# A change to a kernel

A Trainium2 kernel in raw Bass. Each change is traced through the code before it is run; then its result is given, and at the end why.

## The inputs

From the reference program:

~~~python
kernel_name = 'mk_flamingo_gated_d2_seqx_r4_22df6d'
~~~

The reference program's inputs, by name, type and shape:

~~~text
x: float32 [4, 512, 512]
ctx_2048: float32 [4, 1601, 512]
mask_BxS2_bk0: bool [4, 1601]
g_xattn: float32 [2]
g_ffn: float32 [2]
L0_ffn_w_up: float32 [1024, 512]
L0_ffn_w_down: float32 [512, 1024]
L1_ffn_weight1: bfloat16 [1408, 512]
L1_ffn_weight2: bfloat16 [1408, 512]
L1_ffn_weight3: bfloat16 [512, 1408]
~~~

## The kernel

This version passes the check below. Parts that the changes do not touch are left out, as marked.

~~~python
from contextlib import ExitStack
import numpy as np
import concourse.bass as bass
from concourse import mybir
# ... lines 5 to 10 stand in the diff
AX = mybir.AxisListType
P = 128
B, S, D = 4, 512, 512
M = 1601
ST = S // P
DC = D // P
MC = (M + P - 1) // P
ML = M - (MC - 1) * P
EPS = 1e-5
class Steps:
    def __init__(self, eng, sem, i=0, per=0):
        self.eng, self.sem, self.i, self.per, self.n = eng, sem, i, per, 0
    def did(self, ins):
        self.n += 1
        return ins.then_inc(self.sem, 1)
    def settle(self):
        self.eng.wait_ge(self.sem, self.i * self.per + self.n)
    def link(self, ins):
        self.did(ins)
        self.settle()
    def close(self):
# ... lines 32 to 44 stand in the diff
    return nc.vector.scalar_tensor_tensor(ve, work[:, 3, :], 0.25, work[:, 4, :], ALU.mult, ALU.add)
MOMENTS = 6
def cross_attention_0(nc, shared, x_dram, ctx_dram, mask_dram, raw_dram, weights_dram):
    X, ident, gates = shared["X"], shared["ident"], shared["gates"]
    with ExitStack() as stack:
        def sb(name, shape, dt=F32):
            return stack.enter_context(nc.sbuf_tensor(name, shape, dt))
        def ps(name, shape):
            return stack.enter_context(nc.psum_tensor(name, shape, F32))
        def sem(name):
            return stack.enter_context(nc.semaphore(name))
        PIECE = (M + 3) // 4
        MP = 4 * PIECE
        SCALE = float(D) ** -0.5
# ... lines 59 to 89 left out
        xn = sb("a_xn", [P, ST, D])
        xnT = sb("a_xnT", [P, DC, S])
        prob = [sb(f"a_prob{j}", [P, MP]) for j in range(2)]
        probT = sb("a_probT", [P, MC, P])
        early = xnT[:].rearrange("p c s -> p (c s)").bitcast(U8)
# ... lines 95 to 106 left out
        stats = sb("a_stats", [P, ST, 6])
        work = sb("a_work", [P, 5, ST])
        mean = sb("a_mean", [P, ST])
        ve = sb("a_ve", [P, ST])
        rstd = sb("a_rstd", [P, ST])
        nhalf = sb("a_nhalf", [P, ST])
        valid = sb("a_valid", [P, B])
        gv = sb("a_gv", [P, B])
        nmax = sb("a_nmax", [P, 2])
# ... lines 116 to 121 left out
        O = [ps(f"a_o{j}", [P, 512]) for j in range(2)]
# ... lines 123 to 143 left out
        consts_ready = sem("a_consts_ready")
        var_ready = sem("a_var_ready")
        rstd_ready = sem("a_rstd_ready")
        xn_ready = sem("a_xn_ready")
        tp_full = sem("a_tp_full")
        tp_copied = [sem("a_tp0_copied_by_act"), sem("a_tp1_copied_by_dve")]
        scores_ready = sem("a_scores_ready")
        max_ready = sem("a_max_ready")
        exp_done = sem("a_exp_done")
# ... lines 153 to 160 left out
        UNITS = 2 * (ST + MC + ST * 4)
        HALF = UNITS // 2
        def units():
            out = []
            for j in range(2):
                out += [("x", j, t) for t in range(ST)] + [("c", j, c) for c in range(MC)]
                for t in range(ST):
                    out += [("p", j, t, g) for g in range(4)]
            return out
# ... lines 170 to 199 left out
            def load(b, j):
                src = ctx_dram[bass.ds(b, 1), :, :]
                sp.dma_start(C[j][:, 0:MC - 1, :],
                             src[:, 0:(MC - 1) * P, :].rearrange("o (c p) d -> p (o c) d", p=P)).then_inc(ctx_loaded[j], 16)
                sp.dma_start(C[j][0:ML, MC - 1, :],
                             src[:, (MC - 1) * P:M, :].rearrange("o p d -> p (o d)")).then_inc(ctx_loaded[j], 16)
# ... lines 206 to 358 left out
                    def copy(unit):
                        n = order[unit]
                        if n % 2 == 0:
                            return
                        dve.wait_ge(tp_full, i * UNITS + n + 1)
                        dst, src = copy_out(unit, n)
                        nc.vector.tensor_copy(dst, src).then_inc(tp_copied[1], 1)
# ... lines 366 to 409 left out
                    def copy(unit):
                        n = order[unit]
                        if n % 2 == 1:
                            return
                        act.wait_ge(tp_full, i * UNITS + n + 1)
                        dst, src = copy_out(unit, n)
                        nc.scalar.copy(dst, src).then_inc(tp_copied[0], 1)
# ... lines 417 to 493 left out
def ffn_0(nc, shared, wu_dram, wd_dram, had_dram):
    X, ident, ident_bf, gates = shared["X"], shared["ident"], shared["ident_bf"], shared["gates"]
    with ExitStack() as stack:
        def sb(name, shape, dt=F32):
            return stack.enter_context(nc.sbuf_tensor(name, shape, dt))
        def ps(name, shape):
            return stack.enter_context(nc.psum_tensor(name, shape, F32))
        def sem(name):
            return stack.enter_context(nc.semaphore(name))
        I = wu_dram.shape[0]
# ... lines 504 to 514 left out
        had = sb("b_had", [P, P])
# ... lines 516 to 520 left out
        nhalf = sb("b_nhalf", [P, ST])
        stats = sb("b_stats", [P, ST, 6])
        work = sb("b_work", [P, 5, ST])
        mean = sb("b_mean", [P, ST])
        ve = sb("b_ve", [P, ST])
        rstd = sb("b_rstd", [P, ST])
        xn = sb("b_xn", [P, ST, D])
# ... lines 528 to 549 left out
        consts_ready = sem("b_consts_ready")
# ... lines 551 to 553 left out
        var_ready = sem("b_var_ready")
        rstd_ready = sem("b_rstd_ready")
        xn_ready = sem("b_xn_ready")
# ... lines 557 to 567 left out
        x_added = sem("b_x_added")
# ... lines 569 to 577 left out
            def pairs(ap):
                ap = ap.rearrange("p (n h k) -> p n h k", h=2, k=half)
                return ap[:, :, 0, :], ap[:, :, 1, :]
# ... lines 581 to 600 left out
            def rsqrt(b):
                pool.wait_ge(var_ready, b + 1)
                nc.gpsimd.tensor_tensor(rstd[:], ve[:], nhalf[:], ALU.pow).then_inc(rstd_ready, 1)
# ... lines 604 to 750 left out
        def _(pe):
# ... lines 752 to 764 left out
            def batch(b, more):
                def transposes(stage, t):
# ... lines 767 to 783 left out
                    last.then_inc(t_full, 1)
                def products(stage, t):
# ... lines 786 to 797 left out
                    elif stage == 2:
                        for c in range(IC):
                            last = nc.tensor.matmul(y[:, c * P:(c + 1) * P], ggT[:, t, c, :], had[:], start=True, stop=True)
                    else:
                        for c in range(IC):
                            last = nc.tensor.matmul(y[:, 0:D], hqT[:, t, c, :], wdT[:, c, :], start=c == 0, stop=c == IC - 1)
                    last.then_inc(y_full, 1)
                for stage in range(4):
                    for t in range(ST + 1):
                        if t < ST:
                            transposes(stage, t)
# ... lines 809 to 816 stand in the diff
        def ps(name, shape):
            return stack.enter_context(nc.psum_tensor(name, shape, F32))
        def sem(name):
            return stack.enter_context(nc.semaphore(name))
        H, CH = 4, 32
# ... lines 822 to 1180 stand in the diff
    with ExitStack() as stack:
        def sb(name, shape, dt=F32):
            return stack.enter_context(nc.sbuf_tensor(name, shape, dt))
        def ps(name, shape):
            return stack.enter_context(nc.psum_tensor(name, shape, F32))
        def sem(name):
            return stack.enter_context(nc.semaphore(name))
        W = weights_dram.shape[2]
# ... lines 1189 to 1193 left out
        nhalf = sb("d_nhalf", [P, ST])
        stats = sb("d_stats", [P, ST, 6])
        work = sb("d_work", [P, 5, ST])
        xmean = sb("d_xmean", [P, ST])
        ve = sb("d_ve", [P, ST])
        rstd = sb("d_rstd", [P, ST])
        xn = sb("d_xn", [P, ST, D])
# ... lines 1201 to 1205 left out
        U = [ps(f"d_u{j}", [P, 2, 512]) for j in range(2)]
        O = [ps(f"d_o{t}", [P, 512]) for t in range(ST)]
        w_loaded = [sem(f"d_w{k}_loaded") for k in range(3)]
        consts_ready = sem("d_consts_ready")
        wt_full = sem("d_wt_full")
        wt_copied = sem("d_wt_copied")
        var_ready = sem("d_var_ready")
        rstd_ready = sem("d_rstd_ready")
        xn_ready = sem("d_xn_ready")
        unit_full = sem("d_unit_full")
        act_done = sem("d_act_done")
        unit_read = sem("d_unit_read")
        h_ready = sem("d_h_ready")
        out_ready = sem("d_out_ready")
        x_added = sem("d_x_added")
        ln_steps = sem("d_ln_steps")
        h_steps = sem("d_h_steps")
        UNITS = ST + FC
        LN_STEPS, H_STEPS = ST + MOMENTS, 3
        tiles = [FC, FC, DC]
        def slot(n):
            return n % 2 if n < ST else (n - ST + 1) % 2
# ... lines 1228 to 1314 left out
        def _(pe):
# ... lines 1316 to 1325 left out
            def turn_x(b):
                for t in range(ST):
# ... lines 1328 to 1331 left out
                    last.then_inc(unit_full, 1)
            def up(b, f):
                n = ST + f
                pe.wait_ge(unit_read, b * UNITS + n + (2 if f == 0 else 1))
# ... lines 1336 to 1340 left out
                last.then_inc(unit_full, 1)
            turn_x(0)
            up(0, 0)
            def batch(b, more):
                for f in range(FC):
# ... lines 1346 to 1350 left out
                    pe.wait_ge(h_ready, b * FC + f + 1)
                    for t in range(ST):
                        if f == 0:
                            pe.wait_ge(x_added, b * ST + t + 1)
                        for part in range(3):
                            last = nc.tensor.matmul(O[t][:], hp[part][:, f, t * P:(t + 1) * P], w3T[:, f, :],
                                                    start=f == 0 and part == 0, stop=f == FC - 1 and part == 2)
# ... lines 1358 to 1364 stand in the diff
        ident_bf = stack.enter_context(nc.sbuf_tensor("ident_bf", [P, P], BF16))
        ident_f16 = stack.enter_context(nc.sbuf_tensor("ident_f16", [P, P], F16))
        gates = stack.enter_context(nc.sbuf_tensor("gates", [P, 4], F32))
        graw = stack.enter_context(nc.sbuf_tensor("gates_raw", [P, 4], F32))
        def sem(name):
            return stack.enter_context(nc.semaphore(name))
        gates_loaded, gates_ready, ident_ready, id_steps, stored = (
            sem(n) for n in ("gates_loaded", "gates_ready", "ident_ready", "ident_steps", "stored"))
        shared = dict(X=X, ident=ident, ident_bf=ident_bf, ident_f16=ident_f16, gates=gates, gates_ready=gates_ready, ident_ready=ident_ready)
        weights = nc.dram_tensor("weights_back", [3, P, w1.shape[0] * w1.shape[1] // P], BF16).ap()
        with nc.Block() as block:
            @block.sync
            def _(sp):
                sp.dma_start(graw[:, 0:2], g_xattn.rearrange("(o n) -> o n", o=1).broadcast_to([P, 2])).then_inc(gates_loaded, 16)
                sp.dma_start(graw[:, 2:4], g_ffn.rearrange("(o n) -> o n", o=1).broadcast_to([P, 2])).then_inc(gates_loaded, 16)
            @block.scalar
            def _(act):
                act.wait_ge(gates_loaded, 32)
                nc.scalar.activation(gates[:], graw[:], ACT.Tanh).then_inc(gates_ready, 1)
            @block.gpsimd
            def _(pool):
                steps = Steps(pool, id_steps)
                for eye in (ident, ident_bf, ident_f16):
                    steps.did(pool.memset(eye[:], 0.0))
                steps.settle()
                for eye in (ident, ident_bf, ident_f16):
                    steps.did(pool.affine_select(out=eye[:], in_=eye[:], compare_op=ALU.not_equal, fill=1.0, base=0,
                                                 pattern=[[-1, P]], channel_multiplier=1))
                steps.settle()
                pool.sem_inc(ident_ready, 1)
        if "A" in stages:
            cross_attention_0(nc, shared, x, ctx, mask, (w1, w2, w3), weights)
# ... lines 1397 to 1403 stand in the diff
            @block.sync
            def _(sp):
                for b in range(B):
                    sp.dma_start(out[b].rearrange("(t p) d -> p t d", p=P), X[:, b * ST:(b + 1) * ST, :]).then_inc(stored, 16)
                sp.wait_ge(stored, 16 * B)
def hadamard(n):
    h = np.ones((1, 1), np.float32)
    while h.shape[0] < n:
        h = np.block([[h, h], [h, -h]])
    return np.ascontiguousarray(h)
_INS = ["x", "ctx_2048", "mask_BxS2_bk0", "g_xattn", "g_ffn", "L0_ffn_w_up", "L0_ffn_w_down",
        "L1_ffn_weight1", "L1_ffn_weight2", "L1_ffn_weight3"]
def kernel(**inputs):
    import concourse.bacc as bacc
# ... lines 1418 to 1425 stand in the diff
    program(nc, *args)
    result = run_bass_kernel_spmd(nc, [arrays], core_ids=[0])
    return result.results[0]["out_x"]
~~~

## The check

Each version is built for the chip and then run in the instruction-level simulator with its race detector on. The run must end, and the outputs must be finite and agree with the reference within bounds. A version can fail by a data race, a semaphore race, a deadlock, NaN or inf, wrong values, a read of memory that it has not written, or a refusal by the build. The simulator fills memory that was never written with NaN and refuses most reads of bytes that still belong to an earlier tile.

## Change 1, to the kernel above

~~~diff
--- before.py
+++ after.py
@@ -5,6 +5,7 @@
 F32 = mybir.dt.float32
 BF16 = mybir.dt.bfloat16
 F16 = mybir.dt.float16
+F32R = mybir.dt.float32r
 U8 = mybir.dt.uint8
 ALU = mybir.AluOpType
 ACT = mybir.ActivationFunctionType
@@ -32,13 +33,13 @@
         assert self.n == self.per, (self.sem, self.n, self.per)
 NF4 = [-1.0, -0.6953125, -0.5234375, -0.39453125, -0.28515625, -0.1845703125, -0.09130859375, 0.0, 0.07958984375, 0.1611328125, 0.24609375, 0.337890625, 0.44140625, 0.5625, 0.72265625, 1.0]
 NF4_UP_TO = [-0.84765625, -0.609375, -0.458984375, -0.33984375, -0.2353515625, -0.138671875, -0.045654296875, 0.039794921875, 0.1201171875, 0.203125, 0.291015625, 0.388671875, 0.5, 0.640625, 0.859375]
-def moments(nc, steps, stats, work, mean, ve):
+def moments(nc, steps, stats, work, mean, ve, half=0.5):
     even, odd = stats[:, :, 1], stats[:, :, 4]
     steps.did(nc.vector.tensor_tensor(work[:, 0, :], even, odd, ALU.add))
     steps.did(nc.vector.tensor_tensor(work[:, 1, :], even, odd, ALU.subtract))
     steps.did(nc.vector.tensor_tensor(work[:, 2, :], stats[:, :, 2], stats[:, :, 5], ALU.add))
     steps.settle()
-    steps.did(nc.vector.tensor_scalar(mean, work[:, 0, :], 0.5, None, ALU.mult))
+    steps.did(nc.vector.tensor_scalar(mean, work[:, 0, :], half, None, ALU.mult))
     steps.did(nc.vector.tensor_tensor(work[:, 3, :], work[:, 1, :], work[:, 1, :], ALU.mult))
     steps.did(nc.vector.tensor_scalar(work[:, 4, :], work[:, 2, :], 1.0 / D, EPS, ALU.mult, ALU.add))
     steps.settle()
@@ -809,8 +810,8 @@
                         if t > 0:
                             products(stage, t - 1)
             batches(pe, batch)
-def cross_attention_1(nc, shared, ctx_dram):
-    X, ident, ident_bf, gates = shared["X"], shared["ident"], shared["ident_bf"], shared["gates"]
+def cross_attention_1(nc, shared, keys_dram, values_dram):
+    X, ident, gates = shared["X"], shared["ident"], shared["gates"]
     with ExitStack() as stack:
         def sb(name, shape, dt=F32):
             return stack.enter_context(nc.sbuf_tensor(name, shape, dt))
@@ -822,359 +823,387 @@
         G = B * ST
         SCALE = float(CH) ** -0.5
         TB = D // P
-        PIECE = (M + 3) // 4
+        MK = keys_dram.shape[2]
+        PIECE = 402
+        STARTS = [0, 400, 800, MK - PIECE]
         KM = 3 * CH
         KA = KM + 2
-        TOP = 2.0 ** 14
-        SUMMED = 9
         RING = 4
-        EXPS, CHUNKS = 2 * MC, MC
-        FROM, TO = .08, .93
-        APART = int(1 * D)
+        POOLED = [0, 1, 2, 3, 5, 6, 8, 9]
+        NP = len(POOLED)
+        EXPS, CHUNKS = H * MC, MC
+        SUMMED = [c for c in range(MC) if c not in POOLED]
         TURN = 4
-        UNITS = 4 + H * TB * 4 + 2
-        V_UNIT, S_UNIT, T_UNIT = 0, 4, UNITS - 2
-        READS = UNITS - S_UNIT
-        kt = [sb(f"c_k{j}", [P, M]) for j in range(2)]
-        krest = sb("c_krest", [P, M])
-        kparts = sb("c_kparts", [P, 3, M], BF16)
+        PAIRS = H * TB * 2
+        UNITS_BY = 10.5
+        kt = [sb(f"c_k{j}", [P, MK]) for j in range(2)]
+        krest = [k[:].bitcast(F32R) for k in kt]
+        khigh = [sb(f"c_khigh{j}", [P, MK], F32R) for j in range(2)]
         xn = sb("c_xn", [P, D])
-        qparts = sb("c_qparts", [P, 2, D], F16)
-        K = [sb(f"c_keys{j}", [KA, H, M], BF16) for j in range(2)]
-        Q = [sb(f"c_queries{j}", [KA, 2, H, D], F16) for j in range(2)]
+        qhigh = sb("c_qhigh", [P, D], F32R)
+        qrest = sb("c_qrest", [P, D], F32R)
+        QZ = [sb(f"c_qdiag{j}", [P, H, D]) for j in range(2)]
+        K = [sb(f"c_keys{j}", [KA, H, MK]) for j in range(2)]
+        Q = [sb(f"c_queries{j}", [KA, H, D]) for j in range(2)]
         VT = [sb(f"c_VT{j}", [P, MC, P]) for j in range(2)]
         prob = [sb(f"c_prob{j}", [P, H, D]) for j in range(RING)]
         psum4 = sb("c_prob_sum", [P, H, D])
-        top = sb("c_top", [1, H, M], BF16)
         ones32 = sb("c_ones", [P, CH])
         stats = sb("c_stats", [P, 1, 6])
         work = sb("c_work", [P, 5, 1])
-        mean = sb("c_mean", [P, 1])
+        nmean = sb("c_nmean", [P, 1])
         ve = sb("c_ve", [P, 1])
         rstd = sb("c_rstd", [P, 1])
+        nshift = sb("c_nshift", [P, 1])
         nhalf = sb("c_nhalf", [P, 1])
-        piece_max = sb("c_piece_max", [P, H * TB, 4])
+        piece_max = sb("c_piece_max", [P, H * TB, 2])
         nmax = sb("c_nmax", [P, H, TB])
-        nmax_top = sb("c_nmax_top", [P, H, TB])
-        nparts = sb("c_nparts", [P, TB, H, 2], F16)
-        nrow = sb("c_nrow", [2 * H, D], F16)
-        od = sb("c_od", [P, 2, D])
+        nhigh = sb("c_nhigh", [P, H, TB], F32R)
+        nparts = sb("c_nparts", [P, TB, H, 2])
+        nrow = sb("c_nrow", [2 * H, D], F32R)
         rden = sb("c_rden", [P, D])
-        STp = [ps(f"c_scores{h}", [P, 2, D]) for h in range(2)]
-        OD = ps("c_out_den", [P, 2, D])
-        U = [ps(f"c_unit{j}", [P, 512]) for j in range(2)]
+        gain = sb("c_gain", [P, D])
+        U = [ps(f"c_unit{j}", [P, 2, 512]) for j in range(2)]
+        STp = [ps(f"c_scores{h}", [P, D]) for h in range(2)]
+        O = ps("c_out", [P, D])
+        DEN = ps("c_den", [P, D])
         k_loaded = [sem(f"c_k_loaded{j}") for j in range(2)]
+        v_loaded = [sem(f"c_v_loaded{j}") for j in range(2)]
         consts_ready = sem("c_consts_ready")
         var_ready = sem("c_var_ready")
         rstd_ready = sem("c_rstd_ready")
-        parts_ready = sem("c_parts_ready")
-        stacked = [sem(f"c_stacked{h}") for h in range(4)]
+        xn_ready = sem("c_xn_ready")
+        khigh_ready = sem("c_khigh_ready")
+        qhigh_ready = sem("c_qhigh_ready")
+        rests_ready = sem("c_rests_ready")
+        stacked = sem("c_stacked")
+        diag_loaded = sem("c_diag_loaded")
         unit_full = sem("c_unit_full")
         unit_read = sem("c_unit_read")
-        values_copied = sem("c_values_copied")
         nparts_ready = sem("c_nparts_ready")
+        rows_full = sem("c_rows_full")
+        nrow_ready = sem("c_nrow_ready")
         nrow_loaded = sem("c_nrow_loaded")
         scores_ready = sem("c_scores_ready")
         exp_done = sem("c_exp_done")
         pv_done = sem("c_pv_done")
+        den_done = sem("c_den_done")
         sums_taken = sem("c_sums_taken")
-        top_loaded = sem("c_top_loaded")
-        od_copied = sem("c_od_copied")
+        gain_ready = sem("c_gain_ready")
         x_added = sem("c_x_added")
-        split_steps = sem("c_split_steps")
+        stat_steps = sem("c_stat_steps")
         max_steps = sem("c_max_steps")
         fin_steps = sem("c_fin_steps")
-        k_dram = ctx_dram.rearrange("b m d -> (b m d)").rearrange("(g p s) -> g p s", p=P, s=M)
-        SPLITS, MAXES, FINS = 6 + MOMENTS, 3, 2
-        STACKS, ROWS = 16 * 2 * 3, 16 * H
-        SCORES0, EXPS0, PV0, SUMS0, OD0, ADDED0, UNITS0 = 1, 2, RING, RING, 1, 1, 2
-        def every_slot(eng, slot, prologue=True):
-            if prologue:
-                slot(-1, TURN - 1, False, True, True)
-            with eng.Fori(0, G // TURN - 1) as i:
+        STATS, MAXES, FINS = 1 + MOMENTS, 2, 1
+        STACKS, ROWS, DIAGS = 16 * H * 6, 16 * H, 16 * H
+        EXPS0, PV0, UNITS0, FULL0, SCORES0 = 2, RING, 2, 1, 1
+        def wait(eng, signal, value):
+            if not isinstance(value, int) or value > 0:
+                eng.wait_ge(signal, value)
+        def every_slot(eng, slot):
+            slot(-1, TURN - 1, False, True, True)
+            for j in range(TURN):
+                slot(j, j, True, True, True)
+            with eng.Fori(1, G // TURN - 1) as i:
                 for j in range(TURN):
                     slot(i * TURN + j, j, True, True, True)
             for j in range(TURN):
                 g = G - TURN + j
                 slot(g, j, True, g < G - 1, g < G - 2)
+        def turn(n, j):
+            return n * 8 + 16 - 8 * j
         block = stack.enter_context(nc.Block())
         @block.sync
         def _(sp):
-            def load(n, j):
-                sp.dma_start(kt[j][:], k_dram[bass.ds(n, 1), :, :].rearrange("o p s -> p (o s)")).then_inc(k_loaded[j], 16)
-            load(0, 0)
-            load(1, 1)
-            def slot(g, j, main, nxt, loads):
+            def load_keys(n, j):
+                sp.dma_start(kt[j][:], keys_dram[bass.ds(n, 1), :, :].rearrange("o p s -> p (o s)")).then_inc(k_loaded[j], 16)
+            def load_values(n, j):
+                src = values_dram[bass.ds(n, 1), :, :]
+                sp.dma_start(VT[j][:, 0:MC - 1, :], src[:, 0:(MC - 1) * P, :].rearrange("o (c p) k -> p (o c) k", p=P)).then_inc(v_loaded[j], 16)
+                sp.dma_start(VT[j][0:ML, MC - 1, :], src[:, (MC - 1) * P:M, :].rearrange("o p k -> p (o k)")).then_inc(v_loaded[j], 16)
+            def load_diagonal(n, j):
+                sp.wait_ge(qhigh_ready, n + 1)
+                sp.wait_ge(unit_full, FULL0 + max(n - 1, 0) * PAIRS if isinstance(n, int) else FULL0 + (n - 1) * PAIRS)
+                for h in range(H):
+                    head = slice(h * CH, (h + 1) * CH)
+                    sp.dma_start(QZ[j][head, h, :], qhigh[head, :].bitcast(F32)).then_inc(diag_loaded, 16)
+            load_keys(0, 0)
+            load_keys(1, 1)
+            sp.wait_ge(consts_ready, 2)
+            load_diagonal(0, 0)
+            sp.wait_ge(consts_ready, 3)
+            def slot(g, j, main, nxt, more):
+                n, o = g + 1, (j + 1) % 2
                 if nxt:
-                    n, o = g + 1, 1 - j
-                    sp.wait_ge(parts_ready, n + 1)
+                    sp.wait_ge(rests_ready, 2 * n + 2)
                     if main:
                         sp.wait_ge(scores_ready, SCORES0 + g * EXPS)
                     for h in range(H):
-                        for part in range(3):
-                            rows, head = slice(part * CH, (part + 1) * CH), slice(h * CH, (h + 1) * CH)
-                            sp.dma_start(K[o][rows, h, :], kparts[head, part, :]).then_inc(stacked[h], 16)
-                            sp.dma_start(Q[o][rows, :, h, :], qparts[head, :, :]).then_inc(stacked[h], 16)
-                    if not main:
-                        sp.wait_ge(consts_ready, 5)
-                        for k in K:
-                            sp.dma_start(k[KM:KM + 1, :, :], top[:]).then_inc(top_loaded, 16)
-                    if loads:
-                        sp.wait_ge(unit_full, n * UNITS + S_UNIT)
-                        load(n + 2, o)
-                    sp.wait_ge(unit_read, UNITS0 + (n + 1) * READS)
+                        head = slice(h * CH, (h + 1) * CH)
+                        for part, (k, q) in enumerate(((khigh[o], qhigh), (krest[o], qhigh), (khigh[o], qrest))):
+                            rows = slice(part * CH, (part + 1) * CH)
+                            sp.dma_start(Q[o][rows, h, :], q[head, :].bitcast(F32)).then_inc(stacked, 16)
+                            sp.dma_start(K[o][rows, h, :], k[head, :].bitcast(F32)).then_inc(stacked, 16)
+                    if main:
+                        sp.wait_ge(pv_done, PV0 + g * CHUNKS)
+                    load_values(n, o)
+                    sp.wait_ge(stacked, (n + 1) * STACKS)
+                if nxt and (not isinstance(n, int) or n + 2 < G):
+                    load_keys(n + 2, o)
+                if more:
+                    load_diagonal(g + 2, j % 2)
+                if nxt:
+                    sp.wait_ge(nrow_ready, n + 1)
                     for h in range(H):
-                        sp.dma_start(Q[o][KM:KA, 0, h, :], nrow[2 * h:2 * h + 2, :]).then_inc(nrow_loaded, 16)
-            slot(-1, 1, False, True, True)
-            with sp.Fori(0, G // 2 - 2) as i:
-                slot(i * 2, 0, True, True, True)
-                slot(i * 2 + 1, 1, True, True, True)
-            slot(G - 4, 0, True, True, True)
-            slot(G - 3, 1, True, True, False)
-            slot(G - 2, 0, True, True, False)
+                        sp.dma_start(Q[o][KM:KA, h, :], nrow[2 * h:2 * h + 2, :].bitcast(F32)).then_inc(nrow_loaded, 16)
+            every_slot(sp, slot)
         @block.gpsimd
         def _(pool):
             steps = Steps(pool, consts_ready)
             steps.link(pool.memset(nhalf[:], -0.5))
-            pool.sem_inc(sums_taken, SUMS0)
-            def rsqrt(n):
+            steps.link(pool.memset(QZ[0][:], 0.0))
+            def normalize(n):
                 pool.wait_ge(var_ready, n + 1)
+                wait(pool, xn_ready, n)
                 nc.gpsimd.tensor_tensor(rstd[:], ve[:], nhalf[:], ALU.pow).then_inc(rstd_ready, 1)
-            def add_up(g, j):
-                pool.wait_ge(pv_done, PV0 + g * CHUNKS)
-                for c in range(1, SUMMED):
-                    pool.wait_ge(exp_done, EXPS0 + g * EXPS + 2 * c + 2)
-                    if c > 1:
-                        pool.wait_ge(sums_taken, SUMS0 + g * SUMMED + c)
-                    a = prob[(j * MC) % RING] if c == 1 else psum4
-                    nc.gpsimd.tensor_tensor(psum4[:], a[:], prob[(j * MC + c) % RING][:], ALU.add).then_inc(sums_taken, 2 if c == 1 else 1)
-            rsqrt(0)
-            steps.link(pool.memset(top[:], TOP))
+                pool.wait_ge(rstd_ready, 2 * n + 1)
+                nc.gpsimd.tensor_tensor(nshift[:], nmean[:], rstd[:], ALU.mult).then_inc(rstd_ready, 1)
+            def rest_of_q(n):
+                pool.wait_ge(qhigh_ready, n + 1)
+                nc.gpsimd.tensor_tensor(qrest[:], xn[:], qhigh[:], ALU.subtract).then_inc(rests_ready, 1)
+            def rest_of_k(n, j):
+                pool.wait_ge(khigh_ready, n + 1)
+                nc.gpsimd.tensor_tensor(krest[j], kt[j][:], khigh[j][:], ALU.subtract).then_inc(rests_ready, 1)
+            def add_gain(g):
+                pool.wait_ge(gain_ready, g + 1)
+                pool.wait_ge(consts_ready, 3)
+                x = X[:, bass.ds(g, 1), :].rearrange("p o d -> p (o d)")
+                nc.gpsimd.tensor_tensor(x, x, gain[:], ALU.add).then_inc(x_added, 1)
+            def add_up(g, j, i):
+                c = POOLED[i]
+                if i == 1:
+                    wait(pool, den_done, g)
+                else:
+                    pool.wait_ge(sums_taken, g * NP + i)
+                pool.wait_ge(exp_done, EXPS0 + g * EXPS + H * (c + 1))
+                a = prob[(j * MC + POOLED[0]) % RING] if i == 1 else psum4
+                nc.gpsimd.tensor_tensor(psum4[:], a[:], prob[(j * MC + c) % RING][:], ALU.add).then_inc(sums_taken, 2 if i == 1 else 1)
+            normalize(0)
+            rest_of_q(0)
+            rest_of_k(0, 0)
+            steps.link(pool.memset(QZ[1][:], 0.0))
+            steps.link(pool.memset(ones32[:], 1.0))
             for j in range(2):
                 steps.link(pool.memset(K[j][KM:KA, :, :], 1.0))
-            steps.link(pool.memset(ones32[:], 1.0))
             def slot(g, j, main, nxt, more):
+                if main and (not isinstance(g, int) or g > 0):
+                    add_gain(g - 1)
                 if main:
-                    add_up(g, j)
+                    add_up(g, j, 1)
+                    add_up(g, j, 2)
                 if more:
-                    rsqrt(g + 2)
-            rsqrt(1)
-            every_slot(pool, slot, prologue=False)
+                    normalize(g + 2)
+                if main:
+                    add_up(g, j, 3)
+                    add_up(g, j, 4)
+                    add_up(g, j, 5)
+                if more:
+                    rest_of_q(g + 2)
+                if main:
+                    add_up(g, j, 6)
+                    add_up(g, j, 7)
+                if more:
+                    rest_of_k(g + 2, j % 2)
+            every_slot(pool, slot)
+            add_gain(G - 1)
+            pool.wait_ge(x_added, G)
         @block.vector
         def _(dve):
             dve.sem_inc(unit_read, UNITS0)
-            dve.sem_inc(x_added, ADDED0)
-            def split(n, j):
-                steps = Steps(dve, split_steps, n, SPLITS)
+            def statistics(n):
+                steps = Steps(dve, stat_steps, n, STATS)
                 x = X[:, bass.ds(n, 1), :].rearrange("p o d -> p (o d)")
+                wait(dve, rstd_ready, 2 * n)
                 steps.link(nc.vector.bn_stats(stats[:, 0, :], x))
-                moments(nc, steps, stats, work, mean[:], ve[:]).then_inc(var_ready, 1)
-                dve.wait_ge(rstd_ready, n + 1)
-                steps.link(nc.vector.tensor_scalar(xn[:], x, mean[:], rstd[:], ALU.subtract, ALU.mult))
-                dve.wait_ge(k_loaded[j], k_turn(n, j))
-                if not isinstance(n, int) or n > 0:
-                    for h in range(H):
-                        dve.wait_ge(stacked[h], n * STACKS)
-                steps.did(nc.vector.tensor_copy(qparts[:, 0, :], xn[:]))
-                steps.link(nc.vector.tensor_copy(kparts[:, 0, :], kt[j][:]))
-                nc.vector.tensor_tensor(qparts[:, 1, :], xn[:], qparts[:, 0, :], ALU.subtract)
-                steps.link(nc.vector.tensor_tensor(krest[:], kt[j][:], kparts[:, 0, :], ALU.subtract))
-                steps.link(nc.vector.tensor_copy(kparts[:, 1, :], krest[:]))
-                nc.vector.tensor_tensor(kparts[:, 2, :], krest[:], kparts[:, 1, :], ALU.subtract).then_inc(parts_ready, 1)
+                moments(nc, steps, stats, work, nmean[:], ve[:], -0.5).then_inc(var_ready, 1)
                 steps.close()
-            def k_turn(n, j):
-                return n * 8 + 16 - 8 * j
+            def maximum(n, k):
+                u = n * PAIRS + k
+                dve.wait_ge(unit_full, FULL0 + u + 1)
+                nc.vector.tensor_reduce(piece_max[:, k // 2, k % 2:k % 2 + 1], U[k % 2][:, :, 0:PIECE], axis=AX.XY, op=ALU.max).then_inc(unit_read, 1)
+            def maxima_done(n):
+                steps = Steps(dve, max_steps, n, MAXES)
+                dve.wait_ge(unit_read, UNITS0 + n * PAIRS + PAIRS)
+                steps.link(nc.vector.tensor_reduce(nmax[:].rearrange("p h t -> p (h t)"), piece_max[:], axis=AX.X, op=ALU.max, negate=True))
+                steps.link(nc.vector.tensor_copy(nhigh[:], nmax[:]))
+                parts = [nparts[:, :, :, a].rearrange("p t h -> p h t") for a in range(2)]
+                nc.vector.tensor_copy(parts[0], nhigh[:]).then_inc(nparts_ready, 1)
+                nc.vector.tensor_tensor(parts[1], nmax[:], nhigh[:], ALU.subtract).then_inc(nparts_ready, 1)
+                wait(dve, nrow_loaded, n * ROWS)
+                dve.wait_ge(rows_full, n + 1)
+                nc.vector.tensor_copy(nrow[:], U[0][0:2 * H, 0, :]).then_inc(nrow_ready, 1)
+                steps.close()
             def finish(g):
                 steps = Steps(dve, fin_steps, g, FINS)
-                dve.wait_ge(od_copied, OD0 + g + 1)
-                steps.link(nc.vector.reciprocal(rden[:], od[:, 1, :]))
-                steps.link(nc.vector.tensor_tensor(rden[:], rden[:], od[:, 0, :], ALU.mult))
-                x = X[:, bass.ds(g, 1), :].rearrange("p o d -> p (o d)")
-                nc.vector.scalar_tensor_tensor(x, rden[:], gates[:, 1:2], x, ALU.mult, ALU.add).then_inc(x_added, 1)
+                dve.wait_ge(den_done, g + 1)
+                steps.link(nc.vector.reciprocal(rden[:], DEN[:]))
+                dve.wait_ge(pv_done, PV0 + (g + 1) * CHUNKS)
+                wait(dve, x_added, g)
+                nc.vector.scalar_tensor_tensor(gain[:], O[:], gates[:, 1:2], rden[:], ALU.mult, ALU.mult).then_inc(gain_ready, 1)
                 steps.close()
-            def maxima(n, o):
-                steps = Steps(dve, max_steps, n, MAXES)
-                for k in range(H * TB * 4):
-                    u = S_UNIT + k
-                    dve.wait_ge(unit_full, n * UNITS + u + 1)
-                    w = PIECE if k % 4 < 3 else M - 3 * PIECE
-                    nc.vector.tensor_reduce(piece_max[:, k // 4, k % 4:k % 4 + 1], U[u % 2][:, 0:w], axis=AX.X, op=ALU.max).then_inc(unit_read, 1)
-                dve.wait_ge(unit_read, UNITS0 + n * READS + T_UNIT - S_UNIT)
-                steps.link(nc.vector.tensor_reduce(nmax[:].rearrange("p h t -> p (h t)"), piece_max[:], axis=AX.X, op=ALU.max, negate=True))
-                parts = [nparts[:, :, :, a].rearrange("p t h -> p h t") for a in range(2)]
-                steps.link(nc.vector.tensor_scalar(parts[0], nmax[:], 1.0 / TOP, None, ALU.mult))
-                steps.link(nc.vector.tensor_scalar(nmax_top[:], parts[0], TOP, None, ALU.mult))
-                nc.vector.tensor_tensor(parts[1], nmax[:], nmax_top[:], ALU.subtract).then_inc(nparts_ready, 1)
-                if not isinstance(n, int) or n > 0:
-                    dve.wait_ge(nrow_loaded, n * ROWS)
-                for half in range(2):
-                    u = T_UNIT + half
-                    dve.wait_ge(unit_full, n * UNITS + u + 1)
-                    nc.vector.tensor_copy(nrow[:, half * 2 * P:(half + 1) * 2 * P],
-                                          U[u % 2][:].bitcast(F16)[0:2 * H, 0:2 * P]).then_inc(unit_read, 1)
-                steps.close()
-            split(0, 0)
+            statistics(0)
             def slot(g, j, main, nxt, more):
+                if more:
+                    statistics(g + 2)
                 if nxt:
-                    maxima(g + 1, (j + 1) % 2)
-                if more:
-                    split(g + 2, j % 2)
+                    for k in range(PAIRS):
+                        maximum(g + 1, k)
+                    maxima_done(g + 1)
                 if main:
                     finish(g)
             every_slot(dve, slot)
-            dve.wait_ge(x_added, ADDED0 + G)
+            dve.wait_ge(gain_ready, G)
         @block.scalar
         def _(act):
             act.sem_inc(exp_done, EXPS0)
-            act.sem_inc(od_copied, OD0)
+            def split_keys(n, j):
+                act.wait_ge(k_loaded[j], turn(n, j))
+                if not isinstance(n, int) or n > 1:
+                    act.wait_ge(unit_full, FULL0 + (n - 1) * PAIRS)
+                    act.wait_ge(stacked, (n - 1) * STACKS)
+                nc.scalar.copy(khigh[j][:], kt[j][:]).then_inc(khigh_ready, 1)
+            def split_queries(n):
+                act.wait_ge(rstd_ready, 2 * n + 2)
+                x = X[:, bass.ds(n, 1), :].rearrange("p o d -> p (o d)")
+                wait(act, rests_ready, 2 * n - 1)
+                nc.scalar.activation(xn[:], x, ACT.Identity, bias=nshift[:], scale=rstd[:]).then_inc(xn_ready, 1)
+                act.wait_ge(xn_ready, n + 1)
+                wait(act, stacked, n * STACKS)
+                wait(act, diag_loaded, n * DIAGS)
+                nc.scalar.copy(qhigh[:], xn[:]).then_inc(qhigh_ready, 1)
             def exponentials(g, j, c):
                 w = P if c < MC - 1 else ML
-                for h in range(2):
-                    act.wait_ge(scores_ready, SCORES0 + g * EXPS + 2 * c + h + 1)
-                    act.wait_ge(pv_done, PV0 + g * CHUNKS + c - RING + 1)
-                    if 0 <= c - RING < SUMMED:
-                        act.wait_ge(sums_taken, SUMS0 + g * SUMMED + c - RING + 1)
-                    nc.scalar.activation(prob[(j * MC + c) % RING][0:w, 2 * h:2 * h + 2, :], STp[h][0:w, :, :], ACT.Exp,
-                                         scale=SCALE).then_inc(exp_done, 1)
-            def value(n, o, u):
-                act.wait_ge(unit_full, n * UNITS + V_UNIT + u + 1)
-                if u < 3:
-                    dst, src = VT[o][:, 4 * u:4 * u + 4, :], U[u % 2][:].rearrange("p (c k) -> p c k", c=4)
-                else:
-                    dst, src = VT[o][0:ML, MC - 1, :], U[u % 2][0:ML, 0:P]
-                nc.scalar.copy(dst, src).then_inc(values_copied, 1)
+                for h in range(H):
+                    act.wait_ge(scores_ready, SCORES0 + g * EXPS + H * c + h + 1)
+                    if h == 0:
+                        act.wait_ge(pv_done, PV0 + g * CHUNKS + c - RING + 1)
+                        if c >= RING and c - RING in POOLED:
+                            act.wait_ge(sums_taken, g * NP + POOLED.index(c - RING) + 1)
+                        elif c < RING and c - RING + MC in POOLED:
+                            wait(act, sums_taken, (g - 1) * NP + POOLED.index(c - RING + MC) + 1)
+                    nc.scalar.activation(prob[(j * MC + c) % RING][0:w, h, :], STp[h % 2][0:w, :], ACT.Exp, scale=SCALE).then_inc(exp_done, 1)
+            split_queries(0)
+            split_keys(0, 0)
             def slot(g, j, main, nxt, more):
                 if not main:
-                    for u in range(S_UNIT):
-                        value(0, 0, u)
+                    split_queries(1)
+                    split_keys(1, 1)
                     exponentials(0, 0, 0)
                     return
                 for c in range(1, MC):
                     exponentials(g, j, c)
-                    for u in range(S_UNIT):
-                        if nxt and c == 1:
-                            value(g + 1, (j + 1) % 2, u)
+                    if c == 4 and more:
+                        split_queries(g + 2)
+                    if c == 6 and more:
+                        split_keys(g + 2, j % 2)
                 if nxt:
                     exponentials(g + 1, j + 1, 0)
-                act.wait_ge(pv_done, PV0 + (g + 1) * CHUNKS)
-                act.wait_ge(x_added, ADDED0 + g)
-                nc.scalar.copy(od[:], OD[:]).then_inc(od_copied, 1)
             every_slot(act, slot)
         @block.tensor
         def _(pe):
+            pe.sem_inc(pv_done, PV0)
             pe.sem_inc(scores_ready, SCORES0)
-            pe.sem_inc(pv_done, PV0)
+            pe.sem_inc(unit_full, FULL0)
             pe.wait_ge(shared["ident_ready"], 1)
-            def unit(n, u):
-                if V_UNIT + 2 <= u < S_UNIT + 2:
-                    pe.wait_ge(values_copied, n * S_UNIT + u - 1)
-                else:
-                    pe.wait_ge(unit_read, UNITS0 + n * READS + max(u - 1 - S_UNIT, u - 2 if u < 2 else 0))
-                return U[u % 2]
-            def units(n, o):
-                def values(u):
-                    def go():
-                        if u == 0:
-                            pe.wait_ge(k_loaded[o], n * 8 + 16 - 8 * o)
-                        bank = unit(n, V_UNIT + u)
-                        for c in range(4 * u, min(4 * u + 4, MC)):
-                            w = P if c < MC - 1 else ML
-                            at = (c % 4) * P
-                            last = nc.tensor.transpose(bank[0:w, at:at + P], kt[o][:, c * P:c * P + w], ident[:])
-                        last.then_inc(unit_full, 1)
-                    return go
-                def scores(k):
-                    def go():
-                        if k % (4 * TB) == 0:
-                            pe.wait_ge(stacked[k // (4 * TB)], (n + 1) * STACKS)
-                        h, t, piece = k // (4 * TB), k // 4 % TB, k % 4
-                        w = PIECE if piece < 3 else M - 3 * PIECE
-                        bank = unit(n, S_UNIT + k)
-                        nc.tensor.matmul(bank[:, 0:w], Q[o][0:KM, 0, h, t * P:(t + 1) * P],
-                                         K[o][0:KM, h, piece * PIECE:piece * PIECE + w], start=True, stop=True).then_inc(unit_full, 1)
-                    return go
-                def rows(half):
-                    def go():
-                        if half == 0:
-                            pe.wait_ge(nparts_ready, n + 1)
-                        bank = unit(n, T_UNIT + half)
-                        for t in range(2):
-                            last = nc.tensor.transpose(bank[:].bitcast(F16)[0:2 * H, t * P:(t + 1) * P],
-                                                       nparts[:, 2 * half + t, :, :].rearrange("p h a -> p (h a)"), shared["ident_f16"][:])
-                        last.then_inc(unit_full, 1)
-                    return go
-                return ([values(u) for u in range(4)] + [scores(k) for k in range(H * TB * 4)], [rows(half) for half in range(2)])
-            def score_atoms(g, j, c):
-                w, p = P if c < MC - 1 else ML, j % 2
-                def atom(h, k, part):
-                    def go():
-                        if c == 0 and h == k == part == 0:
-                            pe.wait_ge(nrow_loaded, (g + 1) * ROWS)
-                        if k == part == 0:
-                            pe.wait_ge(exp_done, EXPS0 + g * EXPS + 2 * c + h - 1)
-                        rows, head = slice(0, KM if part else KA), 2 * h + k
-                        ins = nc.tensor.matmul(STp[h][0:w, k, :], K[p][rows, head, c * P:c * P + w], Q[p][rows, part, head, :],
-                                               start=part == 0, stop=part == 1)
-                        if k == part == 1:
-                            ins.then_inc(scores_ready, 1)
-                    return D, go
-                return [atom(h, k, part) for h in range(2) for k in range(2) for part in range(2)]
-            def out_atom(g, j, c):
-                def go():
-                    w = P if c < MC - 1 else ML
-                    if c == 0:
-                        pe.wait_ge(od_copied, OD0 + g)
-                    pe.wait_ge(exp_done, EXPS0 + g * EXPS + 2 * c + 2)
+            def pair(n, o, k):
+                h, t, half = k // (2 * TB), k // 2 % TB, k % 2
+                if k == 0:
+                    pe.wait_ge(diag_loaded, (n + 1) * DIAGS)
+                    pe.wait_ge(khigh_ready, n + 1)
+                    wait(pe, nrow_ready, n)
+                pe.wait_ge(unit_read, n * PAIRS + k + 1)
+                for e in range(2):
+                    at = STARTS[2 * half + e]
+                    last = nc.tensor.matmul(U[k % 2][:, e, 0:PIECE], QZ[o][:, h, t * P:(t + 1) * P].bitcast(F32R), khigh[o][:, at:at + PIECE], start=True, stop=True)
+                last.then_inc(unit_full, 1)
+            def rows(n):
+                pe.wait_ge(nparts_ready, 2 * (n + 1))
+                for t in range(TB):
+                    last = nc.tensor.transpose(U[0][0:2 * H, 0, t * P:(t + 1) * P], nparts[:, t, :, :].rearrange("p h a -> p (h a)"), ident[:])
+                last.then_inc(rows_full, 1)
+            def score(g, j, c, h):
+                w, p = P if c < MC - 1 else ML + 1, j % 2
+                if c == 0 and h == 0:
+                    pe.wait_ge(stacked, (g + 1) * STACKS)
+                    pe.wait_ge(nrow_loaded, (g + 1) * ROWS)
+                pe.wait_ge(exp_done, g * EXPS + H * c + h + 1)
+                nc.tensor.matmul(STp[h % 2][0:w, :], K[p][:, h, c * P:c * P + w].bitcast(F32R), Q[p][:, h, :].bitcast(F32R), start=True, stop=True).then_inc(scores_ready, 1)
+            def out(g, j, c):
+                w = P if c < MC - 1 else ML
+                if c == 0:
+                    pe.wait_ge(v_loaded[j % 2], 2 * turn(g, j % 2))
+                    wait(pe, gain_ready, g)
+                pe.wait_ge(exp_done, EXPS0 + g * EXPS + H * (c + 1))
+                for h in range(H):
+                    last = nc.tensor.matmul(O[h * CH:(h + 1) * CH, :], VT[j % 2][0:w, c, h * CH:(h + 1) * CH],
+                                            prob[(j * MC + c) % RING][0:w, h, :], start=c == 0, stop=c == MC - 1)
+                return last
+            def den(g, j, c):
+                k = ML if c == MC - 1 else P
+                for h in range(H):
+                    last = nc.tensor.matmul(DEN[h * CH:(h + 1) * CH, :], ones32[0:k, :], prob[(j * MC + c) % RING][0:k, h, :],
+                                            start=c == SUMMED[0], stop=False)
+                return last
+            def den_of_sum(g):
+                pe.wait_ge(sums_taken, (g + 1) * NP)
+                for h in range(H):
+                    last = nc.tensor.matmul(DEN[h * CH:(h + 1) * CH, :], ones32[:], psum4[:, h, :], start=False, stop=True)
+                last.then_inc(den_done, 1)
+            def out_and_den(g, j, c):
+                last = out(g, j, c)
+                if c in SUMMED:
+                    last = den(g, j, c)
+                last.then_inc(pv_done, 1)
+            def slot(g, j, main, nxt, more):
+                n, o = g + 1, (j + 1) % 2
+                if not main:
+                    for k in range(PAIRS):
+                        pair(n, o, k)
+                    rows(n)
+                    pe.wait_ge(consts_ready, 6)
                     for h in range(H):
-                        last = nc.tensor.matmul(OD[h * CH:(h + 1) * CH, 0, :], VT[j % 2][0:w, c, h * CH:(h + 1) * CH],
-                                                prob[(j * MC + c) % RING][0:w, h, :], start=c == 0, stop=c == MC - 1)
-                    if c < SUMMED:
-                        last.then_inc(pv_done, 1)
-                return 4 * D, go
-            def den_atom(g, j, c):
-                def go():
-                    for a in [prob[(j * MC + c) % RING]] + [psum4] * (c == MC - 1):
-                        k = ML if c == MC - 1 and a is not psum4 else P
-                        if a is psum4:
-                            pe.wait_ge(sums_taken, SUMS0 + (g + 1) * SUMMED)
-                        for h in range(H):
-                            last = nc.tensor.matmul(OD[h * CH:(h + 1) * CH, 1, :], ones32[0:k, :], a[0:k, h, :], start=c == SUMMED, stop=a is psum4)
-                    last.then_inc(pv_done, 1)
-                return 4 * D, go
-            def slot(g, j, main, nxt, more):
-                early, late = units(g + 1, (j + 1) % 2) if nxt else ([], [])
-                if not main:
-                    for go in early + late:
-                        go()
-                    pe.wait_ge(consts_ready, 5)
-                    pe.wait_ge(top_loaded, 32)
-                    for _, go in score_atoms(0, 0, 0):
-                        go()
+                        score(n, j + 1, 0, h)
                     return
-                atoms = []
+                given = 0
+                def pairs(upto):
+                    nonlocal given
+                    while nxt and given < min(PAIRS, upto):
+                        pair(n, o, given)
+                        given += 1
+                rate = PAIRS / (UNITS_BY - 1)
                 for c in range(1, MC):
-                    atoms += score_atoms(g, j, c)
-                    if c == MC - 1:
-                        rows_at = len(atoms)
-                    atoms.append(out_atom(g, j, c - 1))
-                atoms += [den_atom(g, j, c) for c in range(SUMMED, MC - 1)]
+                    score(g, j, c, 0)
+                    pairs(int((c - 1 + .25) * rate))
+                    score(g, j, c, 1)
+                    pairs(int((c - 1 + .5) * rate))
+                    score(g, j, c, 2)
+                    pairs(int((c - 1 + .75) * rate))
+                    score(g, j, c, 3)
+                    pairs(int(c * rate))
+                    if c == MC - 1 and nxt:
+                        pairs(PAIRS)
+                        rows(n)
+                    out_and_den(g, j, c - 1)
                 if nxt:
-                    atoms += score_atoms(g + 1, j + 1, 0)
-                atoms += [out_atom(g, j, MC - 1), den_atom(g, j, MC - 1)]
-                total, done, given, since = sum(cost for cost, _ in atoms[:rows_at]), 0, 0, 0
-                for at, (cost, go) in enumerate(atoms):
-                    if at == rows_at:
-                        for row in early[given:] + late:
-                            row()
-                        given = len(early)
-                    go()
-                    done += cost
-                    since = min(since + cost, 1 * APART)
-                    share = (done / total - FROM) / (TO - FROM)
-                    while given < len(early) and given < share * len(early) and since >= APART:
-                        early[given]()
-                        given += 1
-                        since -= APART
+                    score(n, j + 1, 0, 0)
+                    score(n, j + 1, 0, 1)
+                pe.wait_ge(exp_done, EXPS0 + (g + 1) * EXPS)
+                den(g, j, MC - 1)
+                den_of_sum(g)
+                out(g, j, MC - 1).then_inc(pv_done, 1)
+                if nxt:
+                    score(n, j + 1, 0, 2)
+                    score(n, j + 1, 0, 3)
             every_slot(pe, slot)
 def ffn_1(nc, shared, weights_dram):
     X, ident, ident_bf, gates = shared["X"], shared["ident"], shared["ident_bf"], shared["gates"]
@@ -1358,7 +1387,7 @@
                         if f == FC - 1:
                             last.then_inc(out_ready, 1)
             batches(pe, batch)
-def program(nc, x, ctx, mask, g_xattn, g_ffn, w_up, w_down, w1, w2, w3, had, out, stages="ABCD"):
+def program(nc, x, ctx, mask, g_xattn, g_ffn, w_up, w_down, w1, w2, w3, had, keys, values, out, stages="ABCD"):
     with ExitStack() as stack:
         X = stack.enter_context(nc.sbuf_tensor("x_resident", [P, B * ST, D], F32))
         ident = stack.enter_context(nc.sbuf_tensor("ident", [P, P], F32))
@@ -1397,7 +1426,7 @@
         if "B" in stages:
             ffn_0(nc, shared, w_up, w_down, had)
         if "C" in stages:
-            cross_attention_1(nc, shared, ctx)
+            cross_attention_1(nc, shared, keys, values)
         if "D" in stages:
             ffn_1(nc, shared, weights)
         with nc.Block() as block:
@@ -1418,8 +1447,12 @@
     from concourse.bass_utils import run_bass_kernel_spmd
     nc = bacc.Bacc("TRN2", target_bir_lowering=False, num_devices=1)
     arrays, args = {}, []
-    for name in _INS + ["hadamard"]:
-        a = hadamard(P) if name == "hadamard" else np.ascontiguousarray(inputs[name])
+    laid_out = {name: np.ascontiguousarray(inputs[name]) for name in _INS}
+    laid_out["hadamard"] = hadamard(P)
+    groups = laid_out["ctx_2048"].reshape(B * ST, P, M)
+    laid_out["keys"] = np.ascontiguousarray(np.concatenate([groups, groups[:, :, M - 1:]], axis=2))
+    laid_out["values"] = np.ascontiguousarray(groups.transpose(0, 2, 1))
+    for name, a in laid_out.items():
         arrays[f"in_{name}"] = a
         args.append(nc.dram_tensor(f"in_{name}", a.shape, mybir.dt.from_np(a.dtype), kind="ExternalInput").ap())
     args.append(nc.dram_tensor("out_x", (B, S, D), F32, kind="ExternalOutput").ap())
~~~

### Trace

1. Hunks in order.
 - `F32R` is added. `moments` gains `half=0.5`.
 - `cross_attention_1` takes `keys_dram, values_dram`. kt is 1602 wide; khigh, qhigh, qrest and nhigh are F32R. QZ, fp32 K/Q, U (2×2 banks), STp, O, DEN and about 25 semaphores are new or altered. All five engine programs are rewritten.
 - `program` and `kernel` pass `keys` and `values`.

2. Host layout. `groups` is [16,128,1601], and `keys` repeats the last column to 1602. `values` is [16,1601,128]. Dictionary order is `_INS` (10), hadamard, keys, values, then out, matching `program(... w3, had, keys, values, out)`. Closes.

3. Space. PSUM: U 4 banks, STp 2, O 1, DEN 1 = 8, exactly full. SBUF bytes per partition:
 - kt 12816, khigh 12816, xn/qhigh/qrest 6144, QZ 16384
 - K 51264, Q 16384, VT 13312, prob 32768, psum4 8192
 - ones 128, small tiles 448, nrow 2048, rden and gain 4096

 The sum is 176800. Shared tensors are 32768+512+256+256+32 = 33824, total 210624. The Trainium skill's SBUF page leaves about 208 KiB, so about 2,200 bytes remain, more than padding of a dozen small tiles needs. Closes.

4. `moments(..., -0.5)` writes -mean. Its variance uses work[1] and work[2], so is unchanged. `nshift = nmean*rstd`, and ACT forms `x*rstd+nshift`. STATS = 1+6 matches one link plus six `did`. The overwrite of nmean waits `rstd_ready, 2 * n`, after pool's read of n-1. `normalize(n)` waits `xn_ready, n` before overwriting rstd and nshift. Closes.

5. Is every row read by a score written? Q and K rows 0:96 come from 24 DMAs, 16·24 = 384 = STACKS. Rows 96:98 of K are memset (consts 5 and 6; PE waits 6), and Q's come from nrow (ROWS = 64). The products are high·high, rest·high and high·rest. The last chunk has w = 66, columns 1536..1601; MK = 1602 covers it. ACT reads only 65 rows of STp. QZ is zeroed before its DMAs: `consts_ready, 2` precedes diagonal 0 and 3 precedes diagonal 1. Closes.

6. Pairs. STARTS 0, 400, 800, 1200 with width 402 end at 1602. Each matmul stays in one bank. Pair u waits `unit_read >= u+1`; with UNITS0 = 2 that means u-1 reads done, so u-2 has been read. The maximum waits FULL0+u+1. `rows(n)` overwrites U[0] after nparts_ready 2(n+1), which follows all 32 reads. Pair 0 of n+1 waits nrow_ready n+1, after DVE copied U[0]. The layout (h a) gives rows 2h, 2h+1, as the DMA takes them. MAXES = 2 links. No bank overlap remains.

7. Scores and exps. With q = 52g+4c+h, PE waits exp_done ≥ q+1; with 2 initial, exp q-2 is done, the last reader of STp[h%2]. ACT waits scores_ready q+2 with 1 initial, which is score q. Closes.

8. prob ring: 52 is divisible by 4, so the slot is (13g+c)%4 for every j. Exp (g,c) waits pv_done 4+13g+c-3, so chunk c-4 is consumed. Pool readers: c=4 needs chunk 0, threshold 8g+1, met by the first add's jump of 2. c=12 needs chunk 8, threshold 8g+7, after i=6. c=0 of the next slot needs chunk 9, threshold 8(g+1), after i=7. Chunks 10, 11, 12 are not pooled. Closes.

9. DEN and O. SUMMED = [4,7,10,11,12]; start falls on 4 and `den_of_sum` stops. Each head has its own 32-partition quadrant, so the zero regions of `start` stay apart. psum4 is rewritten only after den_done g. Could PE write DEN or O while DVE reads it? out(g,0) waits gain_ready g, and gain is written after both reads. At the reciprocal PE is in out(12), bank O; the read of O waits that chunk's pv_done. Gain has one PSUM operand, and GpSimd adds it from SBUF. Closes.

10. Tile turnover.
 - khigh[j] for n waits all pairs of n-2 and stacks of n-2.
 - kt[o] reloads after `stacked, (n+1)*STACKS`, so krest was read.
 - qhigh waits rests 2n-1, stacks n·384 and diagonals n·64; qrest inherits that through qhigh_ready.
 - VT[o] waits PV0+13g, so chunk 12 of g-1 is done.
 - K/Q[o] wait scores 1+52g.
 - QZ waits pairs of n-2.
 - k_loaded gives 16, 16, 32 for n = 0, 1, 2; v_loaded doubles it for two DMAs.

 The waits take full multiples, as the Trainium skill's DMA page requires. Closes.

11. Deadlock, middle slot g. SP stacks g+1 (rests made in pool slot g-1), then waits qhigh g+2. ACT makes that after c=4, needing normalize(g+2), which pool does after exps of c=2 and DVE statistics at slot start. Pool's rest_of_q then frees adds 6 and 7, which exp c=12 and the next c=0 need. SP then loads nrow; PE needs it only after c=12. PE's rows need 32 maxima; DVE waits finish(g-1), whose gain waits x_added g-1, made at the start of pool slot g-1. No cycle. Prologue: SP waits consts 2, while pool needs var_ready 1, keys and qhigh 0 before later memsets. Closes.

12. Tail. Fori covers g = 4..11, then 12..15. load_keys stops at 15 (n=13 loads 15, n=14 none); `more` ends at g=13, making n=15. Pool adds gain 15 after the loop. Closes.

13. Operand legality. F32R matmuls use even widths (402, 66, 512, 128) and both operands are F32R views. DMAs bitcast both ends to F32, so the DMA page's cast rule, by which a float32r destination always casts, is avoided on HWDGE. K and QZ are memset and DMA-filled as F32, then viewed as F32R; the Trainium skill does not say whether the build objects. The bytes copied are already rounded values, and 0.0 and 1.0 are exact.

14. Weighing: no fault was found. The riskiest new access is the in-place `krest[j]` over kt while ACT and DMAs use it; `pool.wait_ge(khigh_ready, n + 1)` and the stacked wait before `load_keys` close it. The residual doubt is the F32R views at build and the margin of about 2,200 bytes. The forecast is a pass.

Verdict before the run: it passes the check (chance of passing: 77 in 100).

### Result

The version passed the check. It also gave the right result on a Trainium2 chip.

## Why change 1 passed

A near version failed with a data race:

~~~text
RaceCondition: Serialization hazard (Pool instruction with Q7 core 6 writing SBUF partitions 96-111 then Pool instruction with Q7 core 0 writing SBUF partitions 96-111): the earlier instruction is Pool instruction #167 and engine Pool is only synchronized with Pool instructions through #164 when the current instruction issues; two Q7 cores both reading, or both writing, the same 16 SBUF partitions at the same time can corrupt data and hang the Pool engine (seen on trn2 hardware). Make the Pool engine wait for the earlier instruction's completion before it issues the current one.
Earlier instruction:
[cut]
~~~

From that version to this one:

~~~diff
--- before.py
+++ after.py
@@ -930,6 +930,7 @@
             load_keys(0, 0)
             load_keys(1, 1)
+            sp.wait_ge(consts_ready, 2)
+            load_diagonal(0, 0)
             sp.wait_ge(consts_ready, 3)
-            load_diagonal(0, 0)
             def slot(g, j, main, nxt, more):
                 n, o = g + 1, (j + 1) % 2
@@ -960,8 +961,6 @@
         def _(pool):
             steps = Steps(pool, consts_ready)
-            steps.did(pool.memset(nhalf[:], -0.5))
-            for j in range(2):
-                steps.did(pool.memset(QZ[j][:], 0.0))
-            steps.settle()
+            steps.link(pool.memset(nhalf[:], -0.5))
+            steps.link(pool.memset(QZ[0][:], 0.0))
             def normalize(n):
                 pool.wait_ge(var_ready, n + 1)
@@ -993,7 +992,8 @@
             rest_of_q(0)
             rest_of_k(0, 0)
-            steps.did(pool.memset(ones32[:], 1.0))
+            steps.link(pool.memset(QZ[1][:], 0.0))
+            steps.link(pool.memset(ones32[:], 1.0))
             for j in range(2):
-                steps.did(pool.memset(K[j][KM:KA, :, :], 1.0))
+                steps.link(pool.memset(K[j][KM:KA, :, :], 1.0))
             def slot(g, j, main, nxt, more):
                 if main and (not isinstance(g, int) or g > 0):
~~~

A Pool instruction whose start partition differs from its neighbour's is the easiest place to break. `pool.memset(K[j][KM:KA, :, :], 1.0)` starts at partition KM = 96, so by the message's counting core 0 writes there. `rest_of_q`, `rest_of_k` and the `ones32` memset start at 0, where core 6 holds 96 to 111.

The rule comes from the message: two cores must not write the same 16 partitions at once, so Pool must wait for the earlier instruction. The GPSIMD skill page supports it: consecutive Pool instructions are no barrier between cores.

The near version used `steps.did(pool.memset(ones32[:], 1.0))` and then `steps.did(pool.memset(K[j][KM:KA, :, :], 1.0))`, with no wait between. Pool #167 is likely the `ones32` memset and the later instruction likely the first K memset.

Here `steps.link(pool.memset(ones32[:], 1.0))` settles at `consts_ready` 4 before the first K memset. Each core takes its share in order, so that wait also covers the two rests. Linking the K memsets (5 and 6) holds back the full-height Pool work of the slots that follow. The kernel before the change linked its K memsets too.

The trace in hindsight. The forecast was right. One sentence of step 13 is false, without harm to its conclusion: the DMAs do not "bitcast both ends to F32", since only the F32R sources are bitcast and `K`, `Q` and `QZ` are F32 tiles already. No single step decided it: the ring, bank and turnover counts of steps 6 to 10, recounted, all hold. The trace has a gap, however. Step 5 uses the K memsets only as a source of bytes ("consts 5 and 6; PE waits 6"), and no step asks which Q7 core writes partitions 96 and up, or why these memsets are linked. That is the hazard on which the near version failed. The result settles the two doubts of step 14: the build takes the F32R views of step 13, and the allocation fits with the roughly 2,200 bytes of step 3. No step rested on left-out lines.

To carry over. Where Pool instructions with different start partitions follow each other on overlapping partitions, count the Q7 cores from each start, and look for a Pool wait on the earlier instruction's completion before the later one, even between memsets of unrelated tensors.
